# A change to a kernel

A Trainium2 kernel in raw Bass. Each change is traced through the code before it is run; then its result is given, and at the end why.

## The inputs

From the reference program:

~~~python
kernel_name = 'mk_adaln_ffn_d2_seqx_r4_989cb8'
~~~

The reference program's inputs, by name, type and shape:

~~~text
x: float32 [32, 64, 1024]
itok_B_8_3872: int32 [32]
itok_B_14_62: int32 [32]
L0_cond_log_dt: float32 [64]
L0_cond_C: float32 [64, 64, 2]
L0_cond_log_A_real: float32 [64, 64]
L0_cond_A_imag: float32 [64, 64]
L0_cond_D: float32 [64]
L0_ffn_qweight: int32 [8, 1024, 32]
L0_ffn_lut4: float32 [1024, 16]
L0_ffn_lut8: float32 [1024, 256]
L0_ffn_bias: float32 [1024]
L1_cond_W: float32 [1024, 1024]
L1_cond_b: float32 [1024]
L1_cond_lora_A: float32 [64, 1024, 16]
L1_cond_lora_B: float32 [64, 1024, 16]
L1_ffn_W: float32 [1024, 1024]
L1_ffn_b: float32 [1024]
L1_ffn_A: float32 [1024, 32]
L1_ffn_Bmat: float32 [32, 1024]
L1_ffn_LiMEs: float32 [8, 32]
~~~

## The kernel

This version passes the check below. Parts that the changes do not touch are left out, as marked.

~~~python
from contextlib import ExitStack
import numpy as np
import concourse.bass as bass
from concourse import mybir
F32 = mybir.dt.float32
BF16 = mybir.dt.bfloat16
F32R = mybir.dt.float32r
I32 = mybir.dt.int32
I16 = mybir.dt.int16
U8 = mybir.dt.uint8
ALU = mybir.AluOpType
ACT = mybir.ActivationFunctionType
AX = mybir.AxisListType
P = 128
B, H, L = 32, 64, 1024
T = B * H
KC = L // P
N = 64
NQ = H // 4
TC = 512
NCH = T // TC
R0, R1_, E = 16, 32, 8
BC = TC // H
EST_T = 64.0
LORA_SCALE = 2.0
DELTA_SCALE = 0.5
TWO_PI = 6.283185
MAGIC = 12582912.0
KPAD = P + L
A17 = 17
LW = 3 * A17 + 1
SPLITS = ((0, 3), (3, 6), (6, 8))
NPAIR = 4
# ... lines 34 to 50 left out
def build_kernel(nc, a, out):
    k_pad = nc.dram_tensor("k_pad", (H, KPAD), F32).ap()
    code_lo = nc.dram_tensor("code_lo", (L, L), U8).ap()
    lut_parts = nc.dram_tensor("lut_parts", (L, 16 * LW), BF16).ap()
    x1_store = nc.dram_tensor("x1_store", (NCH, P, KC, TC), F32).ap()
    high_rows = nc.dram_tensor("high_rows", (T,), U8).ap()
    ctx = ExitStack()
    with ctx:
        ctx.enter_context(nc.allow_non_contiguous_dma(reason="biases and the skip weights: a few KB, once"))
        def sb(name, shape, dt):
            return ctx.enter_context(nc.sbuf_tensor(name, shape, dt))
        def sem(name):
            return ctx.enter_context(nc.semaphore(name))
# ... lines 64 to 75 left out
        with ExitStack() as layer0:
            w01 = layer0.enter_context(nc.sbuf_tensor("w01", [P, 2 * KC * L], F32))
            w2 = layer0.enter_context(nc.sbuf_tensor("w2", [P, KC * L], F32))
        hi_lo = sb("hi_lo", [P, 2 * KC * L], F32R)
        w_low = sb("w_low", [P, KC * L], F32R)
        ps = ctx.enter_context(nc.psum_tensor("ps", [P, 8, 512], F32))
        ident = cst[:, C_ID:C_ID + P]
        def cc(at, n=1):
            at = at if at < C_LORA else at - 512
            return cst[:, at:at + n]
# ... lines 86 to 127 left out
        w1t = w2[:, :].rearrange("p (k o) -> p k o", k=KC)
        mid = act[:, :, 0:T]
        w_hi = hi_lo[:, 0:KC * L].rearrange("p (k o) -> p k o", k=KC)
        w_lo = w_low[:, :].rearrange("p (k o) -> p k o", k=KC)
# ... lines 132 to 148 left out
        zp = r3[0:R1_, 0:T]
        bm = r3[0:R1_, T:T + L]
        wt = u[0:E, L:2 * L]
        stage = [v[:, TC * i:TC * i + TC] for i in range(2)]
        rows_out = tail.rearrange("p (t two) l -> p t two l", two=2)
        cst_in = sem("cst_in"); ssm_in = sem("ssm_in"); q_loaded = sem("q_loaded"); lut_loaded = sem("lut_loaded")
        len_in = sem("len_in"); d_in = sem("d_in"); bias_in = sem("bias_in")
        held = sem("held")
        dve = sem("dve"); pool = sem("pool")
        act_id = sem("act_id"); act_dup = sem("act_dup"); act_ex = sem("act_ex"); act_big = sem("act_big")
        act_code = sem("act_code"); pool_pow = sem("pool_pow"); pool_parts = sem("pool_parts"); act_shift = sem("act_shift")
        act_lo = sem("act_lo"); code_t_ready = sem("code_t_ready")
        dve_lo = sem("dve_lo"); dve_ssm = sem("dve_ssm"); dve_k = sem("dve_k")
        pe_dup = sem("pe_dup"); pe_code = sem("pe_code"); pe_k = sem("pe_k")
        masks_ready = sem("masks_ready"); p_ready = sem("p_ready"); qc_ready = sem("qc_ready")
        k_stored = sem("k_stored"); lo_stored = sem("lo_stored"); parts_stored = sem("parts_stored")
        xq_in = sem("xq_in"); toe_hi_in = sem("toe_hi_in"); toe_lo_in = sem("toe_lo_in"); conv_hi = sem("conv_hi"); rep_in = [sem("rep_in0"), sem("rep_in1")]; lp_in = sem("lp_in")
        xm_done = sem("xm_done"); lb_done = sem("lb_done"); oh_done = sem("oh_done")
        px_full = sem("px_full"); px_free = sem("px_free"); conv_done = sem("conv_done"); ys_done = sem("ys_done")
        sq_done = sem("sq_done"); unit_done = sem("unit_done");
        mux = [sem("mux%d" % n) for n in range(4)]; mux_free = sem("mux_free"); bits_done = sem("bits_done")
        high_done = sem("high_done"); high_out = sem("high_out"); high_in = sem("high_in"); xr_in = sem("xr_in")
        l0_full = sem("l0_full"); l0_free = sem("l0_free"); l0_sel = sem("l0_sel"); l0_pick = sem("l0_pick"); xt_full = sem("xt_full")
        xres_full = sem("xres_full"); w1_in = sem("w1_in"); w1_full = sem("w1_full"); w1_free = sem("w1_free")
        x1_out = sem("x1_out"); x1_in = sem("x1_in"); x_used = sem("x_used"); w_split = sem("w_split")
        split_hi = sem("split_hi"); split_lo = sem("split_lo"); w_rounded = sem("w_rounded")
        ids_in = sem("ids_in"); aw_in = sem("aw_in"); lmask_in = sem("lmask_in"); la_in = sem("la_in"); lbn_in = sem("lbn_in")
        aw_full = sem("aw_full"); aw_done = sem("aw_done"); bt_full = sem("bt_full"); bt_done = sem("bt_done")
        in_full = sem("in_full"); in_done = sem("in_done"); c_full = sem("c_full"); c_free = sem("c_free")
        zh_full = sem("zh_full"); zh_done = sem("zh_done")
        g_full = sem("g_full"); g_dve = sem("g_dve"); g_act = sem("g_act"); w2_in = [sem("w2_in%d" % n) for n in range(5)]
        w2_full = sem("w2_full"); w2_free = sem("w2_free"); bm_in = sem("bm_in")
        f_full = sem("f_full"); f_free = sem("f_free"); st_used = sem("st_used"); row_free = sem("row_free")
        out_done = sem("out_done")
        block = ctx.enter_context(nc.Block())
        @block.sync
        def _(sp):
            sp.dma_start(cst[:, 0:P], a["cst"][:, 0:P]).then_inc(cst_in, 16)
            sp.dma_start(cst[:, P:C_END - 512], a["cst"][:, 640:C_END]).then_inc(cst_in, 16)
            for b in range(8):
                sp.dma_start(q_in[:, :, b, :], a["L0_ffn_qweight"][b].rearrange("(o p) w -> p o w", p=P)
                             ).then_inc(q_loaded, 16)
            sp.dma_start(ids[:, :], a["itok_B_14_62"].rearrange("(one b) -> one b", one=1)).then_inc(ids_in, 16)
            sp.dma_start(frow, a["feature_rows"].partition_broadcast(P)).then_inc(len_in, 16)
            for hh in range(4):
                sp.dma_start(lens_i[32 * hh:32 * hh + 32, :],
                             a["itok_B_8_3872"].rearrange("(b one) -> b one", one=1)).then_inc(len_in, 16)
            sp.dma_start(lut_in, a["L0_ffn_lut8"].rearrange("(o p) (a b) -> p o a b", p=P, a=16)).then_inc(lut_loaded, 16)
            sp.dma_start(lut4_in, a["L0_ffn_lut4"].rearrange("(o p) b -> p o b", p=P)).then_inc(lut_loaded, 16)
# ... lines 198 to 211 left out
            toe_src = bass.AP(k_pad.tensor, 1, [[4 * KPAD, NQ], [1, P], [KPAD, 4], [1, L]])
            with sp.Fori(0, NQ) as q:
                sp.wait_ge(xm_done, q + 1)
                for hh in range(4):
                    sp.dma_start(xq[32 * hh:32 * hh + 32], x_h[bass.ds(q * 4 + hh, 1)].rearrange("h b l -> (h b) l")
                                 ).then_inc(xq_in, 16)
                sp.wait_ge(lo_stored, 16)
                for half in range(2):
                    sp.wait_ge(oh_done, q * 4 + 2 * half + 2)
                    sp.sem_inc(held, 1)
                    for g in range(4):
                        sp.dma_start(rep[half][:, g // 2, (g % 2) * L:(g % 2 + 1) * L],
                                     lo_rep[bass.ds(q, 1), 4 * half + g]
                                     ).then_inc(rep_in[half], 16)
                sp.wait_ge(parts_stored, 16)
                sp.wait_ge(lb_done, q * 4 + 4)
                sp.sem_inc(held, 1)
                sp.dma_start(lp, lp_src[bass.ds(q, 1)]).then_inc(lp_in, 16)
                sp.wait_ge(k_stored, 80)
                for part, sem_in, used in ((1, toe_hi_in, conv_hi), (0, toe_lo_in, conv_done)):
                    sp.wait_ge(used, q + 1)
                    for hh in range(4):
                        sp.dma_start(toe[:, hh, 512 * part:512 * part + 512],
                                     toe_src[bass.ds(q, 1), :, hh, 512 * part:512 * part + 512]).then_inc(sem_in, 16)
            sp.wait_ge(high_done, 1)
            for hh in range(4):
# ... lines 238 to 243 left out
            x_rows = a["x"].rearrange("b h l -> (b h) l").rearrange("(c t p) l -> c p t l", c=NCH, p=P)
            with sp.Fori(0, NCH) as c:
                sp.wait_ge(xt_full, c * 8 + 8)
                sp.dma_start(xrow, x_rows[bass.ds(c, 1)]).then_inc(xr_in, 16)
                for s in range(2):
                    sp.wait_ge(w1_full, c * 4 + 2 * s + 2)
                    sp.dma_start(w_in, a["L1_cond_W"].rearrange("(n p) i -> n p i", p=P)[bass.ds(c * 2 + s, 1)]
                                 ).then_inc(w1_in, 16)
            sp.wait_ge(w1_full, 4 * NCH + 2)
            sp.wait_ge(ids_in, 16)
            lora_a = a["L1_cond_lora_A"].rearrange("n (k p) r -> n p k r", p=P)
            lora_b = a["L1_cond_lora_B"].rearrange("n (k p) r -> n p k r", p=P)
            with sp.Fori(0, NCH) as c:
                sp.wait_ge(l0_free, c * 8 + 10)
                sp.dma_start(x1_store[bass.ds(c, 1)].rearrange("c p k t -> (c p) k t"),
                             act[:, :, bass.ds(c * TC, TC)]).then_inc(x1_out, 16)
                sp.wait_ge(in_full, c + 1)
                who = []
                for n in range(BC):
                    who.append(sp.value_load(ids[0:1, bass.ds(c * BC + n, 1)], min_val=0, max_val=63))
                    sp.dma_start(la[:, :, R0 * n:R0 * n + R0], lora_a[bass.ds(who[n], 1)]).then_inc(la_in, 16)
                sp.wait_ge(xt_full, 8 * NCH + 8)
                sp.wait_ge(in_done, c + 1)
                sp.sem_inc(held, 1)
                sp.dma_start(lmask, a["cst"][:, C_LORA:C_LORA + TC]).then_inc(lmask_in, 16)
                sp.wait_ge(bt_full, c * 2 + 2)
                for n in range(BC):
                    sp.dma_start(lbn[:, :, R0 * n:R0 * n + R0], lora_b[bass.ds(who[n], 1)]).then_inc(lbn_in, 16)
            for n in range(KC):
                if n == 0:
                    sp.wait_ge(l0_free, 8 * NCH + 2)
                if n == 4:
                    sp.wait_ge(in_full, NCH + 1)
                if n >= 5:
                    sp.wait_ge(w2_full, 2 * n - 8)
                sp.dma_start(w_in2[n % 5], a["L1_ffn_W"][P * n:P * n + P, :].rearrange("p (b l) -> p b l", b=2)
                             ).then_inc(w2_in[n % 5], 16)
                if n == 4:
                    sp.wait_ge(c_full, 8 * NCH)
                    sp.wait_ge(zh_full, NCH)
                    sp.dma_start(bm, a["L1_ffn_Bmat"]).then_inc(bm_in, 16)
            o_rows = out.rearrange("b h l -> (b h) l").rearrange("(c t p) (two l) -> c p t two l", c=NCH, p=P, two=2)
            sp.wait_ge(x1_out, 16 * NCH)
            with sp.Fori(0, NCH) as c:
                sp.wait_ge(split_lo, c * 8 + 8 * NCH + 8)
                sp.dma_start(mid[:, :, bass.ds(c * TC, TC)], x1_store[bass.ds(c, 1)].rearrange("c p k t -> (c p) k t")
                             ).then_inc(x1_in, 16)
                sp.wait_ge(row_free, c * 8 + 12)
                for t in range(4):
                    sp.dma_start(o_rows[bass.ds(c, 1), :, t], rows_out[:, t]).then_inc(out_done, 16)
            sp.wait_ge(out_done, 64 * NCH + 64)
        @block.gpsimd
        def _(pl):
            pl.sem_inc(xm_done, 1)
            pl.sem_inc(lb_done, 4)
            pl.memset(zeros, 0.0).then_inc(pool, 1)
            pl.memset(d_col, 0.0).then_inc(pool, 1)
            pl.memset(small[:, 8:136], 1.0).then_inc(pool, 1)
            pl.memset(small[0:R1_, 3:4], 0.0).then_inc(pool, 1)
            pl.wait_ge(pool, 4)
            for hh in range(4):
                pl.dma_start(d_col[32 * hh:32 * hh + 1, :],
                             a["L0_cond_D"].rearrange("(q hh) -> hh q", hh=4)[hh:hh + 1, :]).then_inc(d_in, 16)
            def over(row, ramp):
                return sm[:, row].unsqueeze(2).broadcast_to([P, H, 32]), ramp.unsqueeze(1).broadcast_to([P, H, 32])
            pl.wait_ge(cst_in, 32)
            pl.wait_ge(dve_ssm, 1)
            pl.tensor_tensor(tp[0], *over(3, cc(C_R32, 32)), ALU.mult).then_inc(pool_pow, 1)
            pl.tensor_tensor(tp[1], *over(3, cc(C_R1, 32)), ALU.mult).then_inc(pool_pow, 1)
            pl.wait_ge(lut_loaded, 32)
            lut_t = lut_in.rearrange("p o a b -> p o b a")
            count = [4]
            def link(*instructions):
                for ins in instructions:
                    ins.then_inc(pool, 1)
                count[0] += len(instructions)
                pl.wait_ge(pool, count[0])
            link(pl.memset(parts[:, :, :, 3 * A17:LW], 0.0))
            for part in range(3):
                high_part, low_part = (parts[:, :, :, A17 * part:A17 * part + 16],
                                       parts[:, :, :, A17 * part + 16:A17 * part + 17])
                link(pl.tensor_copy(high_part, lut_t), pl.tensor_copy(low_part, lut4_in.unsqueeze(3)))
                if part < 2:
                    link(pl.tensor_tensor(lut_t, lut_t, high_part, ALU.subtract),
                         pl.tensor_tensor(lut4_in.unsqueeze(3), lut4_in.unsqueeze(3), low_part, ALU.subtract))
            pl.sem_inc(pool_parts, 1)
            pl.wait_ge(act_big, 5)
            pl.tensor_tensor(tp[4], tp[4], tp[1], ALU.mult).then_inc(qc_ready, 1)
            pl.wait_ge(masks_ready, 1)
            pl.wait_ge(aw_full, 1)
            with pl.Fori(0, NQ) as q:
                pl.wait_ge(xq_in, q * 64 + 64)
                pl.wait_ge(px_full, q * 4 + 2)
                pl.tensor_tensor(xm.rearrange("p (c l) -> p c l", c=KC),
                                 xq.rearrange("p (c l) -> p c l", c=KC)[:, :, ::-1],
                                 mask_rev.rearrange("p (c l) -> p c l", c=KC), ALU.mult).then_inc(xm_done, 1)
                pl.wait_ge(lp_in, q * 16 + 16)
                for pr in range(NPAIR):
                    pl.wait_ge(unit_done, q * 12 + 3 * pr + 3)
                    for g in range(2):
                        ins = pl.tensor_tensor(
                            lb[pr % 2][:, g],
                            lp[:, 2 * pr + g, 0:3 * A17].rearrange("p (s a) -> p s a", s=3).unsqueeze(2)
                            .broadcast_to([P, 3, 8, A17]),
                            cc(C_OWN, 8).unsqueeze(1).unsqueeze(3).broadcast_to([P, 3, 8, A17]), ALU.mult)
                    ins.then_inc(lb_done, 1)
        @block.scalar
        def _(ac):
# ... lines 352 to 410 left out
            def take(q, u):
                pr, j = u // 3, u % 3
                ac.wait_ge(mux[3], q * 12 + u + 2)
                first, end = SPLITS[j]
                src = ps[:, 2 + 2 * j:4 + 2 * j, 0:A17 * 8 * (end - first)].rearrange(
                    "p g (k o a) -> p g k o a", a=A17, o=8)
                for w, row in ((wh, 0), (wl, 16)):
                    ins = ac.activation(
                        w[:, first:end, bass.ds(q * 64 + 16 * pr, 16)].rearrange("p k (g o) -> p g k o", g=2),
                        src[:, :, :, :, row], ACT.Copy)
                ins.then_inc(mux_free, 1)
            def masked_rows(q):
                for k in range(2):
                    ac.wait_ge(px_full, q * 4 + k + 5)
                    ac.activation(ut[:, 4 * k:4 * k + 4], ps[:, k].rearrange("p (c t) -> p c t", c=4), ACT.Copy
                                  ).then_inc(px_free, 1)
            def quad(q, last):
                for u in range(9):
                    take(q, u)
                ac.wait_ge(ys_done, q + 2)
                ac.activation(junk, ys, ACT.Square, accum_out=ssq[:, bass.ds(q, 1)]).then_inc(sq_done, 1)
                take(q, 9)
                for k in range(2):
                    ac.wait_ge(px_full, q * 4 + k + 7)
                    dst = act[:, 4 * k:4 * k + 4, TC:TC + T].rearrange("p c (b h) -> p c b h", b=B)
                    ac.activation(dst[:, :, :, bass.ds(q * 4, 4)],
                                  ps[:, k].rearrange("p (c hh b) -> p c b hh", c=4, hh=4), ACT.Copy
                                  ).then_inc(px_free, 1)
                take(q, 10)
                if not last:
                    masked_rows(q + 1)
                take(q, 11)
# ... lines 443 to 447 left out
            masked_rows(0)
            with ac.Fori(0, NQ - 1) as q:
                quad(q, False)
            quad(NQ - 1, True)
            ac.wait_ge(mux[3], 12 * NQ + 1)
            ac.wait_ge(unit_done, 12 * NQ + 6)
            with ac.Fori(0, NCH) as c:
                for m in range(KC):
                    ac.wait_ge(xt_full, c * 8 + m + 9)
                    ac.wait_ge(l0_free, c * 8 + m + 1)
                    ac.activation(xres[m % 2], ps[:, 4 + m % 2, :], ACT.Copy).then_inc(xres_full, 1)
                    if m in (1, 5):
                        for b in range(2):
                            ac.wait_ge(w1_full, c * 4 + m // 2 + b + 3)
                            ac.activation(w1t[:, 4 * b:4 * b + 4, bass.ds(c * 256 + P * (m // 4), P)],
                                          ps[:, 6 + b].rearrange("p (k o) -> p k o", k=4), ACT.Copy
                                          ).then_inc(w1_free, 1)
            def split(chunk, seq):
                for k in range(KC):
                    ac.wait_ge(x_used, seq * 8 + k + 1)
                    ac.activation(x_hi[:, k], act[:, k, bass.ds(chunk * TC, TC)], ACT.Copy).then_inc(split_hi, 1)
            ac.wait_ge(l0_free, 8 * NCH + 2)
            split(0, 0)
            for m in range(KC):
                ac.activation(w_hi[:, :, P * m:P * m + P], w1t[:, :, P * m:P * m + P], ACT.Copy).then_inc(w_rounded, 1)
            def cond(c, last):
                for b in range(2):
                    ac.wait_ge(bt_full, c * 2 + b + 3)
                    ac.activation(lbt[:, TC * b:TC * b + TC], ps[:, 4 + b, :], ACT.Copy).then_inc(bt_done, 1)
                ac.wait_ge(x1_out, c * 16 + 16)
                for m in range(KC):
                    if m == KC - 1:
                        split(0 if last else c + 1, c + 1)
                    ac.wait_ge(c_full, c * 8 + m + 1)
                    ac.activation(mid[:, m, bass.ds(c * TC, TC)], ps[:, m % 4, :], ACT.Identity,
                                  bias=bias[:, KC + m:KC + m + 1]).then_inc(c_free, 1)
                ac.wait_ge(zh_full, c + 1)
                ac.activation(zh[:, bass.ds(c * TC, TC)], ps[0:R1_ + E, 7, :], ACT.Identity, bias=zbias
                              ).then_inc(zh_done, 1)
            with ac.Fori(0, NCH - 1) as c:
                cond(c, False)
            cond(NCH - 1, True)
            def w2_rows(n):
                for b in range(2):
                    ac.wait_ge(w2_full, 2 * n + b + 1)
                    ac.activation(w_hi[:, 4 * b:4 * b + 4, P * n:P * n + P],
                                  ps[:, 4 + 2 * (n % 2) + b].rearrange("p (k o) -> p k o", k=4), ACT.Copy
                                  ).then_inc(w_rounded, 1)
            for n in range(5):
                w2_rows(n)
            ac.wait_ge(g_dve, 11)
            ac.activation(gs[2], gs[1], ACT.Exp).then_inc(g_act, 1)
            for n in range(5, KC):
                w2_rows(n)
            ac.wait_ge(g_dve, 23)
            ac.activation(gs[4], gs[0], ACT.Exp, scale=-2.0).then_inc(g_act, 1)
            for b in range(2):
                ac.wait_ge(g_full, 4 + b)
                ac.activation(wt[:, TC * b:TC * b + TC], ps[0:E, 6 + b, :], ACT.Copy).then_inc(g_act, 1)
            def ffn(c, last):
                for m in range(KC):
                    if m == 6 and not last:
                        split(c + 1, c + NCH + 1)
                    ac.wait_ge(st_used, c * 8 + m + 3)
                    if m == 0:
                        ac.wait_ge(out_done, c * 64 + 64)
                    ac.activation(rows_out[:, :, m // 4, P * (m % 4):P * (m % 4) + P],
                                  ps[:, 4 + m % 4].rearrange("p (t o) -> p t o", t=4), ACT.Copy).then_inc(row_free, 1)
            with ac.Fori(0, NCH - 1) as c:
                ffn(c, False)
            ffn(NCH - 1, True)
        @block.tensor
        def _(pe):
            pe.sem_inc(conv_done, 1)
            pe.sem_inc(conv_hi, 1)
            pe.sem_inc(px_full, 4)
            pe.sem_inc(x_used, 8)
            pe.sem_inc(in_full, 1)
            pe.sem_inc(bt_full, 2)
            pe.sem_inc(unit_done, 6)
            pe.wait_ge(cst_in, 32)
            pe.wait_ge(act_dup, 4)
            for s in range(4):
                mm = pe.transpose(ps[:, 0, 64 * s:64 * s + 64], dup[:, s].rearrange("p d n -> p (d n)"),
# ... lines 532 to 548 left out
            for h in range(H):
                r = 32 * (h % 4)
                mm = pe.matmul(ps[r:r + 32, 1, 32 * (h // 4):32 * (h // 4) + 32], tp[2][:, h], tp[4][:, h],
                               start=(h < 4), stop=True, skip_group_check=True)
            mm.then_inc(pe_k, 1)
            def unit(q, u):
# ... lines 555 to 558 left out
                pe.wait_ge(mux_free, q * 12 + u + 1)
                first, end = SPLITS[j]
                for k in range(first, end):
                    at = A17 * 8 * (k - first)
                    for g in range(2):
                        for part in range(3):
                            mm = pe.matmul(ps[:, 2 + 2 * j + g, at:at + A17 * 8], oh[pr % 2][:, g, k * P:k * P + P],
                                           lb[pr % 2][:, g, part].rearrange("p o a -> p (o a)"), start=(part == 0),
                                           stop=(part == 2), skip_group_check=True)
                mm.then_inc(unit_done, 1)
            def transposes(src, q, batch):
                pe.wait_ge(px_free, q * 4 + batch + 1)
                for c in range(4):
                    k = 4 * (batch % 2) + c
                    mm = pe.transpose(ps[:, batch % 2, c * P:c * P + P], src[:, k * P:k * P + P], ident)
                mm.then_inc(px_full, 1)
            def convolve(bank, j):
                lo = max(512 * bank, P * j)
                for hh in range(4):
                    mm = pe.matmul(ps[32 * hh:32 * hh + 32, bank, lo - 512 * bank:512], ut[:, j, 32 * hh:32 * hh + 32],
                                   toe[:, hh, lo - P * j:512 * bank + 512 - P * j],
                                   start=(j == 0), stop=(j == 4 * bank + 3), skip_group_check=True)
                return mm
            after = {0: ((1, 0),), 1: ((1, 1),), 2: ((1, 2),), 3: ((1, 3),), 4: ((1, 4),), 5: ((1, 5),),
                     6: ((1, 6), (1, 7)), 7: ((0, 0), (0, 1)), 8: ((0, 2), (0, 3))}
            def quad(q, last):
                for u in range(3 * NPAIR):
# ... lines 586 to 597 left out
                    if u == 10:
                        pe.wait_ge(ys_done, q + 2)
                        transposes(ys, q, 2)
                        transposes(ys, q, 3)
                if not last:
                    pe.wait_ge(xm_done, q + 3)
                    transposes(xm, q + 1, 0)
# ... lines 605 to 609 left out
            transposes(xm, 0, 1)
            with pe.Fori(0, NQ - 1) as q:
                quad(q, False)
            quad(NQ - 1, True)
            pe.sem_inc(xt_full, 8)
            pe.sem_inc(w1_full, 2)
            pe.wait_ge(mux_free, 12 * NQ + 3)
            pe.wait_ge(px_free, 4 * NQ + 2)
            with pe.Fori(0, NCH) as c:
                for m in range(KC):
                    def products():
                        pe.wait_ge(l0_free, c * 8 + m + 1)
                        for bank, w in ((m % 2, wl), (2 + m % 2, wh)):
                            for k in range(KC):
                                mm = pe.matmul(ps[:, bank, :], w[:, k, P * m:P * m + P],
                                               act[:, k, bass.ds(c * TC + TC, TC)], start=(k == 0), stop=(k == KC - 1))
                        mm.then_inc(l0_full, 1)
                    def x_rows():
                        pe.wait_ge(xres_full, c * 8 + m + 1)
                        for t in range(4):
                            mm = pe.transpose(ps[:, 4 + m % 2, P * t:P * t + P], xrow[:, t, P * m:P * m + P], ident)
                        mm.then_inc(xt_full, 1)
# ... lines 632 to 647 left out
            def product(bank, m, seq, split_wait):
                for k in range(KC):
                    if m == 0:
                        split_wait(seq * 8 + k + 1)
                    for part, (w, x) in enumerate(((w_hi, x_hi), (w_hi, x_lo), (w_lo, x_hi))):
                        mm = pe.matmul(ps[:, bank, :], w[:, k, P * m:P * m + P], x[:, k], start=(k == 0 and part == 0),
                                       stop=False)
                    if m == KC - 1:
                        mm.then_inc(x_used, 1)
            with pe.Fori(0, NCH) as c:
                pe.wait_ge(l0_free, c * 8 + 10)
                pe.wait_ge(la_in, c * 128 + 128)
                pe.wait_ge(in_done, c + 1)
                for k in range(KC):
                    mm = pe.matmul(ps[:, 6, :], la[:, k], act[:, k, bass.ds(c * TC, TC)], start=(k == 0),
                                   stop=(k == KC - 1))
                mm.then_inc(in_full, 1)
# ... lines 665 to 671 left out
                for m in range(KC):
                    pe.wait_ge(c_free, c * 8 + m + 1)
                    pe.wait_ge(w_split, m + 1)
                    product(m % 4, m, c, lambda n: pe.wait_ge(split_lo, n))
                    if m == 0:
                        pe.wait_ge(bt_done, c * 2 + 4)
                        pe.wait_ge(in_done, c + 2)
                    pe.matmul(ps[:, m % 4, :], lbt[:, P * m:P * m + P], inter, start=False, stop=True
                              ).then_inc(c_full, 1)
                pe.wait_ge(zh_done, c + 1)
                for k in range(KC):
                    pe.wait_ge(c_free, c * 8 + k + 5)
                    pe.sem_inc(held, 1)
                    mm = pe.matmul(ps[0:R1_ + E, 7, :], aw[:, k, :], mid[:, k, bass.ds(c * TC, TC)], start=(k == 0),
                                   stop=(k == KC - 1))
                mm.then_inc(zh_full, 1)
            def w2_rows(n):
                pe.wait_ge(w2_in[n % 5], 16 * (n // 5) + 16)
                for b in range(2):
                    if n >= 2:
                        pe.wait_ge(w2_free, 2 * n + b - 3)
                    for k in range(4):
                        mm = pe.transpose(ps[:, 4 + 2 * (n % 2) + b, P * k:P * k + P],
                                          w_in2[n % 5][:, b, P * k:P * k + P], ident)
                    mm.then_inc(w2_full, 1)
            w2_rows(0)
            pe.wait_ge(zh_done, NCH + 1)
            anchors = zh.rearrange("r (n two) -> r n two", two=2)[:, :, 1]
            for g in range(8):
                pe.matmul(ps[:, 0, E * g:E * g + E], anchors[0:R1_, P * g:P * g + P], lim_sb[:, R1_:R1_ + E],
                          start=True, stop=True, skip_group_check=True)
            for g in range(8):
                mm = pe.matmul(ps[:, 3, E * g:E * g + E], anchors[R1_:R1_ + E, P * g:P * g + P],
                               cst[R1_:R1_ + E, R1_:R1_ + E], start=True, stop=True, skip_group_check=True)
            mm.then_inc(g_full, 1)
            w2_rows(1)
            pe.wait_ge(g_dve, 2)
            pe.transpose(ps[0:2, 1, 0:P], g1[0][:, 0:2], ident).then_inc(g_full, 1)
            w2_rows(2)
            pe.wait_ge(g_dve, 5)
            pe.matmul(ps[:, 2, 0:2], ones[0:2, :], g1[2][0:2, 0:2], start=True, stop=True).then_inc(g_full, 1)
            for n in range(3, KC):
                w2_rows(n)
            def weights(c, m):
                pe.wait_ge(f_free, c * 8 + m + 1)
                product(m % 4, m, c + NCH, lambda n: pe.wait_ge(split_lo, n))
            def experts(c, m):
                pe.matmul(ps[:, m % 4, :], bm[:, P * m:P * m + P], zp[:, bass.ds(c * TC, TC)], start=False,
                          stop=True).then_inc(f_full, 1)
            def rows(c, m):
                pe.wait_ge(f_free, c * 8 + m + 5)
                pe.wait_ge(row_free, c * 8 + m + 1)
                for t in range(4):
                    mm = pe.transpose(ps[:, 4 + m % 4, P * t:P * t + P], stage[m % 2][:, P * t:P * t + P], ident)
                mm.then_inc(st_used, 1)
            pe.sem_inc(st_used, 2)
            pe.wait_ge(w2_free, 16)
            pe.wait_ge(g_dve, 6)
            weights(0, 0)
            pe.wait_ge(g_dve, 30)
            for g in range(8):
                mm = pe.transpose(ps[0:E, 6 + g // 4, P * (g % 4):P * (g % 4) + P], gs[5][:, g], ident)
                if g % 4 == 3:
                    mm.then_inc(g_full, 1)
            weights(0, 1)
            pe.wait_ge(g_act, 4)
            for b in range(2):
                mm = pe.matmul(ps[0:R1_, 4 + b, :], lim_sb[0:E, 0:R1_], wt[:, TC * b:TC * b + TC], start=True, stop=True)
            mm.then_inc(g_full, 1)
            weights(0, 2)
            pe.wait_ge(bm_in, 16)
            pe.wait_ge(g_dve, 32)
            for m in range(3):
                experts(0, m)
            for m in range(3, KC):
                weights(0, m)
                if m == 3:
                    rows(0, 0)
                    rows(0, 1)
                else:
                    rows(0, m - 2)
                experts(0, m)
            rows(0, KC - 2)
            with pe.Fori(1, NCH) as c:
                for m in range(KC):
                    weights(c, m)
                    experts(c, m)
                    if m:
                        rows(c, m - 1)
                    else:
                        rows(c - 1, KC - 1)
            rows(NCH - 1, KC - 1)
        @block.vector
        def _(ve):
            count = [0]
            def link(ins):
                count[0] += 1
                ins.then_inc(dve, 1)
                ve.wait_ge(dve, count[0])
            ve.sem_inc(oh_done, 4)
            ve.sem_inc(f_free, 4)
            ve.sem_inc(ys_done, 1)
            ve.sem_inc(mux[3], 1)
# ... lines 775 to 782 left out
            def over(row, ramp):
                return sm[:, row].unsqueeze(2).broadcast_to([P, H, 32]), ramp.unsqueeze(1).broadcast_to([P, H, 32])
# ... lines 785 to 858 left out
            def quad(q, last):
# ... lines 860 to 868 left out
                def level(step, u):
                    pr, j = u // 3, u % 3
                    first, end = SPLITS[j]
                    w = (8, 4, 2, 1)[step]
                    rows = ps[:, 2 + 2 * j:4 + 2 * j, 0:A17 * 8 * (end - first)].rearrange(
                        "p g (ko a) -> p g ko a", a=A17)
                    if step:
                        ve.wait_ge(mux[step - 1], q * 12 + u + 1)
                    else:
                        ve.wait_ge(unit_done, q * 12 + u + 7)
                    ve.sem_inc(held, 1)
                    m = byte[:, 3 - step, 2 * pr:2 * pr + 2, 8 * first:8 * end]
                    ve.copy_predicated(rows[:, :, :, 0:w], m.unsqueeze(3).broadcast_to([P, 2, 8 * (end - first), w]),
                                       rows[:, :, :, w:2 * w]).then_inc(mux[step], 1)
                for u in range(3 * NPAIR):
# ... lines 884 to 887 left out
                    if u:
                        level(3, u - 1)
                    if u % 3 == 2 and (u < 6 or not last):
                        pr = u // 3
                        nxt = (pr + 2) % 4
# ... lines 893 to 902 left out
                level(3, u)
            with ve.Fori(0, NQ - 1) as q:
                quad(q, False)
            quad(NQ - 1, True)
            ve.wait_ge(sq_done, NQ + 1)
            ve.tensor_scalar(high[:, :], ssq[:, :], EST_T * EST_T, None, ALU.is_gt).then_inc(high_done, 1)
            ve.sem_inc(l0_free, 2)
            ve.wait_ge(high_in, 16)
            with ve.Fori(0, NCH) as c:
                ve.wait_ge(l0_free, c * 8 + 2)
                ve.tensor_copy(high_now, high_all[:, bass.ds(c * TC, TC)]).then_inc(l0_pick, 1)
                for m in range(KC):
                    if m == 0:
                        ve.wait_ge(l0_pick, c + 1)
                    ve.wait_ge(l0_full, c * 8 + m + 1)
                    ve.sem_inc(held, 1)
                    ve.copy_predicated(ps[:, m % 2, :], high_now, ps[:, 2 + m % 2, :]).then_inc(l0_sel, 1)
                    ve.wait_ge(l0_sel, c * 8 + m + 1)
                    ve.wait_ge(xres_full, c * 8 + m + 3)
                    ve.scalar_tensor_tensor(act[:, m, bass.ds(c * TC, TC)], ps[:, m % 2, :], bias[:, m:m + 1],
                                            xres[m % 2], ALU.add, ALU.add).then_inc(l0_free, 1)
            ve.sem_inc(in_done, 1)
            def split(chunk, seq):
                for k in range(KC):
                    ve.wait_ge(split_hi, seq * 8 + k + 1)
                    ve.tensor_tensor(x_lo[:, k], act[:, k, bass.ds(chunk * TC, TC)], x_hi[:, k].bitcast(F32),
                                     ALU.subtract).then_inc(split_lo, 1)
            def projections(c):
                ve.wait_ge(in_full, c + 2)
                ve.wait_ge(lmask_in, c * 16 + 16)
                ve.tensor_tensor(inter, ps[:, 6, :], lmask, ALU.mult).then_inc(in_done, 1)
            split(0, 0)
            for m in range(KC):
                ve.wait_ge(w_rounded, m + 1)
                block_m = w1t[:, :, P * m:P * m + P]
                ve.tensor_tensor(w_lo[:, :, P * m:P * m + P], block_m, w_hi[:, :, P * m:P * m + P].bitcast(F32),
                                 ALU.subtract).then_inc(w_split, 1)
                if m == 1:
                    projections(0)
            split(1, 1)
            with ve.Fori(1, NCH - 1) as c:
                projections(c)
                split(c + 1, c + 1)
            projections(NCH - 1)
            split(0, NCH)
            def w2_rows(n):
                for b in range(2):
                    ve.wait_ge(w_rounded, KC + 2 * n + b + 1)
                    at = (slice(None), slice(4 * b, 4 * b + 4), slice(P * n, P * n + P))
                    ve.tensor_tensor(w_lo[at], ps[:, 4 + 2 * (n % 2) + b].rearrange("p (k o) -> p k o", k=4),
                                     w_hi[at].bitcast(F32), ALU.subtract).then_inc(w2_free, 1)
            def step(ins):
                gate[0] += 1
                ins.then_inc(g_dve, 1)
                ve.wait_ge(g_dve, gate[0])
            gate = [0]
            wide = lambda x: x.unsqueeze(2).broadcast_to([P, 8, E])
            w2_rows(0)
            ve.wait_ge(g_full, 1)
            step(ve.tensor_copy(gt.rearrange("p s g e -> p s (g e)"), ps[:, 0:4:3, 0:64]))
            step(ve.tensor_reduce(g1[0][:, 0:2], gt, AX.XY, ALU.max, apply_absolute_value=True))
            w2_rows(1)
            ve.wait_ge(g_full, 2)
            step(ve.tensor_reduce(g1[1][0:2, 0:1], ps[0:2, 1, 0:P], AX.X, ALU.max))
            step(ve.tensor_scalar(g1[1][0:2, 1:2], g1[1][0:2, 0:1], 1e-6, None, ALU.max))
            step(ve.tensor_scalar(g1[2][0:2, 0:2], cst[0:2, 0:2], g1[1][0:2, 1:2], None, ALU.mult))
            w2_rows(2)
            ve.wait_ge(g_full, 3)
            step(ve.reciprocal(g1[3][:, 0:2], ps[:, 2, 0:2]))
            step(ve.tensor_scalar(g1[3][:, 2:4], g1[3][:, 0:2], 0.5, None, ALU.mult))
            step(ve.tensor_scalar(gs[0], gt[:, 0], g1[3][:, 2:3], None, ALU.mult))
            step(ve.scalar_tensor_tensor(gs[0], gt[:, 1], g1[3][:, 3:4], gs[0], ALU.mult, ALU.add))
            step(ve.tensor_reduce(g1[4], gs[0], AX.X, ALU.max))
            step(ve.tensor_tensor(gs[1], gs[0], wide(g1[4]), ALU.subtract))
            w2_rows(3)
            w2_rows(4)
            ve.wait_ge(g_act, 1)
            step(ve.tensor_reduce(g1[5], gs[2], AX.X, ALU.add))
            step(ve.reciprocal(g1[6], g1[5]))
            step(ve.tensor_tensor(gs[1], gs[2], wide(g1[6]), ALU.mult))
            for g in range(8):
                step(ve.max(gs[3][:, g], gs[1][:, g]))
            step(ve.tensor_tensor(gs[0], gs[1], wide(gs[3][:, :, 1]), ALU.subtract))
            for n in range(5, KC):
                w2_rows(n)
            ve.wait_ge(g_act, 2)
            step(ve.tensor_scalar(gs[4], gs[4], 1.0, None, ALU.add))
            step(ve.reciprocal(gs[4], gs[4]))
            step(ve.tensor_tensor(gs[2], gs[1], gs[4], ALU.mult))
            step(ve.tensor_reduce(g1[7], gs[2], AX.X, ALU.add))
            step(ve.tensor_scalar(g1[8], g1[7], 1e-9, None, ALU.add))
            step(ve.reciprocal(g1[9], g1[8]))
            step(ve.tensor_tensor(gs[5], gs[2], wide(g1[9]), ALU.mult))
            ve.wait_ge(g_full, 6)
            for b in range(2):
                step(ve.scalar_tensor_tensor(
                    zp[:, 2 * TC * b:2 * TC * b + 2 * TC].rearrange("r (n two) -> r n two", two=2),
                    zh[0:R1_, 2 * TC * b:2 * TC * b + 2 * TC].rearrange("r (n two) -> r n two", two=2), DELTA_SCALE,
                    ps[0:R1_, 4 + b, :].unsqueeze(2).broadcast_to([R1_, TC, 2]), ALU.mult, ALU.mult))
            def ffn(c, last):
                ve.wait_ge(x1_in, c * 16 + 16)
                for m in range(KC):
                    ve.wait_ge(f_full, c * 8 + m + 1)
                    ve.wait_ge(st_used, c * 8 + m + 1)
                    ve.scalar_tensor_tensor(stage[m % 2], ps[:, m % 4, :], bias[:, 2 * KC + m:2 * KC + m + 1],
                                            mid[:, m, bass.ds(c * TC, TC)], ALU.add, ALU.add).then_inc(f_free, 1)
                    if m == 6 and not last:
                        split(c + 1, c + NCH + 1)
            with ve.Fori(0, NCH - 1) as c:
                ffn(c, False)
            ffn(NCH - 1, True)
_INPUTS = ["x", "itok_B_8_3872", "itok_B_14_62", "L0_cond_log_dt", "L0_cond_C", "L0_cond_log_A_real", "L0_cond_A_imag",
           "L0_cond_D", "L0_ffn_qweight", "L0_ffn_lut4", "L0_ffn_lut8", "L0_ffn_bias", "L1_cond_W", "L1_cond_b",
           "L1_cond_lora_A", "L1_cond_lora_B", "L1_ffn_W", "L1_ffn_b", "L1_ffn_A", "L1_ffn_Bmat", "L1_ffn_LiMEs"]
def kernel(**inputs):
    import concourse.bacc as bacc
    from concourse.bass_utils import run_bass_kernel_spmd
    nc = bacc.Bacc("TRN2", target_bir_lowering=False, num_devices=1)
    arrays = {name: np.ascontiguousarray(inputs[name]) for name in _INPUTS}
    arrays["cst"], arrays["feature_rows"] = shape_constants()
    aps = {name: nc.dram_tensor("in_" + name, x.shape, mybir.dt.from_np(x.dtype), kind="ExternalInput").ap()
           for name, x in arrays.items()}
    out = nc.dram_tensor("out_rows", (B, H, L), F32, kind="ExternalOutput").ap()
    build_kernel(nc, aps, out)
    result = run_bass_kernel_spmd(nc, [{"in_" + name: x for name, x in arrays.items()}], core_ids=[0])
    return result.results[0]["out_rows"]
~~~

## The check

Each version is built for the chip and then run in the instruction-level simulator with its race detector on. The run must end, and the outputs must be finite and agree with the reference within bounds. A version can fail by a data race, a semaphore race, a deadlock, NaN or inf, wrong values, a read of memory that it has not written, or a refusal by the build. The simulator fills memory that was never written with NaN and refuses most reads of bytes that still belong to an earlier tile.

## Change 1, to the kernel above

~~~diff
--- before.py
+++ after.py
@@ -170,7 +170,7 @@
         high_done = sem("high_done"); high_out = sem("high_out"); high_in = sem("high_in"); xr_in = sem("xr_in")
         l0_full = sem("l0_full"); l0_free = sem("l0_free"); l0_sel = sem("l0_sel"); l0_pick = sem("l0_pick"); xt_full = sem("xt_full")
         xres_full = sem("xres_full"); w1_in = sem("w1_in"); w1_full = sem("w1_full"); w1_free = sem("w1_free")
-        x1_out = sem("x1_out"); x1_in = sem("x1_in"); x_used = sem("x_used"); w_split = sem("w_split")
+        x1_out = sem("x1_out"); x1_in = [sem("x1_in%d" % k) for k in range(KC)]; x_used = sem("x_used"); w_split = sem("w_split")
         split_hi = sem("split_hi"); split_lo = sem("split_lo"); w_rounded = sem("w_rounded")
         ids_in = sem("ids_in"); aw_in = sem("aw_in"); lmask_in = sem("lmask_in"); la_in = sem("la_in"); lbn_in = sem("lbn_in")
         aw_full = sem("aw_full"); aw_done = sem("aw_done"); bt_full = sem("bt_full"); bt_done = sem("bt_done")
@@ -283,14 +283,24 @@
                     sp.wait_ge(zh_full, NCH)
                     sp.dma_start(bm, a["L1_ffn_Bmat"]).then_inc(bm_in, 16)
             o_rows = out.rearrange("b h l -> (b h) l").rearrange("(c t p) (two l) -> c p t two l", c=NCH, p=P, two=2)
-            sp.wait_ge(x1_out, 16 * NCH)
-            with sp.Fori(0, NCH) as c:
-                sp.wait_ge(split_lo, c * 8 + 8 * NCH + 8)
-                sp.dma_start(mid[:, :, bass.ds(c * TC, TC)], x1_store[bass.ds(c, 1)].rearrange("c p k t -> (c p) k t")
-                             ).then_inc(x1_in, 16)
+            def residual(c, first):
+                for k in range(KC):
+                    sp.wait_ge(split_lo, c * 8 + 8 * NCH + k + 1)
+                    if not first:
+                        sp.wait_ge(f_free, c * 8 + k - 3)
+                    sp.sem_inc(held, 1)
+                    sp.dma_start(mid[:, k, bass.ds(c * TC, TC)],
+                                 x1_store[bass.ds(c, 1), :, k].rearrange("c p t -> (c p) t")).then_inc(x1_in[k], 16)
+            def results(c):
                 sp.wait_ge(row_free, c * 8 + 12)
                 for t in range(4):
                     sp.dma_start(o_rows[bass.ds(c, 1), :, t], rows_out[:, t]).then_inc(out_done, 16)
+            sp.wait_ge(x1_out, 16 * NCH)
+            residual(0, True)
+            with sp.Fori(0, NCH - 1) as c:
+                residual(c + 1, False)
+                results(c)
+            results(NCH - 1)
             sp.wait_ge(out_done, 64 * NCH + 64)
         @block.gpsimd
         def _(pl):
@@ -497,13 +507,14 @@
                 w2_rows(n)
             ac.wait_ge(g_dve, 11)
             ac.activation(gs[2], gs[1], ACT.Exp).then_inc(g_act, 1)
-            for n in range(5, KC):
-                w2_rows(n)
+            w2_rows(5)
             ac.wait_ge(g_dve, 23)
             ac.activation(gs[4], gs[0], ACT.Exp, scale=-2.0).then_inc(g_act, 1)
             for b in range(2):
                 ac.wait_ge(g_full, 4 + b)
                 ac.activation(wt[:, TC * b:TC * b + TC], ps[0:E, 6 + b, :], ACT.Copy).then_inc(g_act, 1)
+            w2_rows(6)
+            w2_rows(7)
             def ffn(c, last):
                 for m in range(KC):
                     if m == 6 and not last:
@@ -710,7 +721,7 @@
             w2_rows(2)
             pe.wait_ge(g_dve, 5)
             pe.matmul(ps[:, 2, 0:2], ones[0:2, :], g1[2][0:2, 0:2], start=True, stop=True).then_inc(g_full, 1)
-            for n in range(3, KC):
+            for n in range(3, 6):
                 w2_rows(n)
             def weights(c, m):
                 pe.wait_ge(f_free, c * 8 + m + 1)
@@ -725,24 +736,29 @@
                     mm = pe.transpose(ps[:, 4 + m % 4, P * t:P * t + P], stage[m % 2][:, P * t:P * t + P], ident)
                 mm.then_inc(st_used, 1)
             pe.sem_inc(st_used, 2)
-            pe.wait_ge(w2_free, 16)
             pe.wait_ge(g_dve, 6)
+            pe.wait_ge(w2_free, 2)
             weights(0, 0)
+            pe.wait_ge(w2_free, 12)
             pe.wait_ge(g_dve, 30)
             for g in range(8):
                 mm = pe.transpose(ps[0:E, 6 + g // 4, P * (g % 4):P * (g % 4) + P], gs[5][:, g], ident)
                 if g % 4 == 3:
                     mm.then_inc(g_full, 1)
+            w2_rows(6)
             weights(0, 1)
+            pe.wait_ge(w2_free, 14)
             pe.wait_ge(g_act, 4)
             for b in range(2):
                 mm = pe.matmul(ps[0:R1_, 4 + b, :], lim_sb[0:E, 0:R1_], wt[:, TC * b:TC * b + TC], start=True, stop=True)
             mm.then_inc(g_full, 1)
+            w2_rows(7)
             weights(0, 2)
             pe.wait_ge(bm_in, 16)
             pe.wait_ge(g_dve, 32)
             for m in range(3):
                 experts(0, m)
+            pe.wait_ge(w2_free, 16)
             for m in range(3, KC):
                 weights(0, m)
                 if m == 3:
@@ -983,8 +999,7 @@
             for g in range(8):
                 step(ve.max(gs[3][:, g], gs[1][:, g]))
             step(ve.tensor_tensor(gs[0], gs[1], wide(gs[3][:, :, 1]), ALU.subtract))
-            for n in range(5, KC):
-                w2_rows(n)
+            w2_rows(5)
             ve.wait_ge(g_act, 2)
             step(ve.tensor_scalar(gs[4], gs[4], 1.0, None, ALU.add))
             step(ve.reciprocal(gs[4], gs[4]))
@@ -993,17 +1008,19 @@
             step(ve.tensor_scalar(g1[8], g1[7], 1e-9, None, ALU.add))
             step(ve.reciprocal(g1[9], g1[8]))
             step(ve.tensor_tensor(gs[5], gs[2], wide(g1[9]), ALU.mult))
+            w2_rows(6)
             ve.wait_ge(g_full, 6)
             for b in range(2):
                 step(ve.scalar_tensor_tensor(
                     zp[:, 2 * TC * b:2 * TC * b + 2 * TC].rearrange("r (n two) -> r n two", two=2),
                     zh[0:R1_, 2 * TC * b:2 * TC * b + 2 * TC].rearrange("r (n two) -> r n two", two=2), DELTA_SCALE,
                     ps[0:R1_, 4 + b, :].unsqueeze(2).broadcast_to([R1_, TC, 2]), ALU.mult, ALU.mult))
+            w2_rows(7)
             def ffn(c, last):
-                ve.wait_ge(x1_in, c * 16 + 16)
                 for m in range(KC):
                     ve.wait_ge(f_full, c * 8 + m + 1)
                     ve.wait_ge(st_used, c * 8 + m + 1)
+                    ve.wait_ge(x1_in[m], c * 16 + 16)
                     ve.scalar_tensor_tensor(stage[m % 2], ps[:, m % 4, :], bias[:, 2 * KC + m:2 * KC + m + 1],
                                             mid[:, m, bass.ds(c * TC, TC)], ALU.add, ALU.add).then_inc(f_free, 1)
                     if m == 6 and not last:
~~~

### Trace

1. Hunks in order.
 - `x1_in` becomes eight semaphores.
 - sync: the loop becomes `residual(c, first)`, eight DMAs into `mid[:, k, chunk]` gated by `split_lo` and `f_free`, plus `results(c)`; `residual(c + 1)` precedes `results(c)`.
 - scalar: `w2_rows(5)` stays between the two Exps, while `w2_rows(6)` and `(7)` follow the `wt` copies.
 - tensor: `w2_rows` 3 to 5 come first; 6 and 7 move between `weights(0, 0..2)`; the `w2_free` waits become 2, 12, 14 and 16.
 - vector: `w2_rows(5)` before `g_act` 2, 6 after `gs[5]`, 7 after `zp`. The `x1_in[m]` wait moves inside the m loop.

2. Semaphore count and shapes. Seven semaphores are added; the printed declarations then come to 112, against the 256 on the core, of which some are reserved. `mid[:, k, ds]` is [128, 512], and `x1_store[ds(c,1), :, k]` becomes [1, 128, 512], then [128, 512]. Both are F32 and the operands match.

3. Can a residual DMA overwrite `mid` that is still read? For c=0, k=0 the wait is `split_lo` ≥ 8·NCH+1 = 65. `split(0, NCH)` on vector is the ninth split, so its increments are 65 to 72. Increment 65+k follows vector's read of `act[:, k]`, which itself waited for `split_hi`, that is, scalar's read. Chunk 0's earlier reader, the `zh` matmul, is covered by sync's own `wait_ge(zh_full, NCH)`. For c=1, k=7 the value is 8+64+8 = 80, the last of `split(1, NCH+1)`. For c=7 it is 56+64+8 = 128, the last of `split(7, 15)`. Each slice is released by its own read.

4. Does the store to DRAM precede the loads? `sp.wait_ge(x1_out, 16 * NCH)` stands before `residual(0, True)`, and the Trainium skill's DMA page says only the full count means the data landed. The full total of eight DMAs is awaited, so yes.

5. Can two DMAs meet one `x1_in[k]` wait? Vector waits for c·16+16 and the DMA for c+1 would raise it further. `f_free` starts at 4, and `(c, m)` brings it to 8c+m+5. `residual(1)`, k=0 waits for 8−3 = 5, which is (0,0) done; k=7 waits for 12, which is (0,7). At c=7, k=7 the value is 60, which is (6,7). The tensor op that increments follows the wait, so the next increment is ordered behind it. The wait also demands the full 16 per trip.

6. Does putting `residual(c+1)` before `results(c)` close a cycle? `residual(1)` needs `split(1, NCH+1)`, made in `ffn(0)` at m=6, and `f_free` 12. Scalar reaches that split after rows 0 to 5; PE issues rows(0,5) after `weights(0,7)`, which supplies `x_used`. None of these needs `results(0)`: scalar's `wait_ge(out_done, c * 64 + 64)` in `ffn(0)` asks 64, while sync's closing total 64·NCH+64 implies a 64 start. `ffn(1)` asks 128, from `results(0)`, which needs `row_free` 12. That takes rows(0,7), issued after `experts(1,0)`; its `weights(1,0)` needs only the split of chunk 1. The same holds at c=6. The last `results(7)` follows the loop. No cycle appears.

7. `weights(0, 0)` with `w2_free` ≥ 2. `w2_rows(n)` fills `w_hi`/`w_lo` columns P·n to P·n+127 for k 0 to 3 and 4 to 7, two increments per n. Column block m=0 therefore needs n=0 only: 2. Later blocks are different bytes. Bank 0 was read by the first `g_dve` step, and `g_dve` ≥ 6 covers the `ps[:, 2, 0:2]` reciprocal, so banks 0 to 3 are released.

8. `g_dve` numbers: 6 reciprocal, 11 the subtract, 12 to 14, 15 to 22 the eight max steps, 23 the subtract, 24 to 30 up to `gs[5]`, 31 and 32 `zp`. `w2_rows` does not advance `gate`, so the constants 11, 23, 30 and 32 stay right.

9. Gate transposes into banks 6 and 7. Their previous user is n=5 (4+2·1+b). `w2_free` ≥ 12 means vector subtracted both halves, after scalar had copied them by `w_rounded`. Then `w2_rows(6)` on PE writes banks 4 and 5; its waits 9 and 10 mean n=4 was released. Scalar reads banks 6 and 7 meanwhile: other banks, no collision.

10. `lim_sb` matmuls into banks 4 and 5 wait for `w2_free` 14, so n=6 is drained by scalar and vector, and for `g_act` 4, so `wt` is whole. `w2_rows(7)` then overwrites banks 6 and 7, whose last readers are the `wt` copies counted by that same `g_act` 4. Vector's `zp` reads banks 4 and 5 after `g_full` 6, while PE writes 6, 7 and 2.

11. Could the four orders lock? PE's 12 needs vector `w2_rows(5)`, needing scalar `w2_rows(5)`, which stands before scalar's wait for `g_dve` 23. `g_act` 2 releases vector to 30. PE posts `g_full` 4 and 5, scalar copies `wt`, then takes n=6; PE already issued `w2_rows(6)`. Vector does n=6 (14), PE posts `g_full` 6 and issues n=7. Vector finishes `zp`, and n=7 gives 16. PE's `weights(0,1)` and `(0,2)` read n=1 and 2, below 12. `wait_ge(w2_free, 16)` stands ahead of `weights(0, 3)`. Progress is complete.

12. `rows(0, 0)` writes bank 4 and `rows(0, 2)` bank 6. `g_dve` 32 and `w2_free` 16 have both been met by PE by then.

13. `w_in2` reloads: n=6 uses slot 1 after `w2_full` 4, n=7 slot 2 after 6, and PE waits for 32 on each. PE now reads slots 1 and 2 after `wt`, and slot 2 possibly beside `zp`. The definition of `w_in2` is left out, so whether a slot shares bytes with `u` or `r3` cannot be read here. `stage` and `rows_out` are written only after `f_full`, which follows PE's read of n=7 in program order.

14. Vector's three waits before `scalar_tensor_tensor`: at m=0 the earlier code already reached that instruction behind three waits; each is on a producer shown above.

15. Weighing. Banks, counts and loop order close. The riskiest new access is `w2_rows(7)` into banks 6 and 7, closed by `pe.wait_ge(g_act, 4)` with `w2_free` 14. The remaining doubt is the unseen placement of `w_in2`, which would give a data race. The forecast is that the version passes.

Verdict before the run: it passes the check (chance of passing: 79 in 100).

### Result

The version passed the check.

## Why change 1 passed

A near version failed with a semaphore race:

~~~text
SemaphoreRace: SP (I-621) increments semaphore 175:x1_in7 from 16 to 32 and is not ordered after DVE (I-5363)'s wait for it >= 16, which can be met by SP (I-492) (incremented it to 16) and also by this update: on hardware the wait may pass after either.
~~~

From that version to this one:

~~~diff
--- before.py
+++ after.py
@@ -284,7 +284,9 @@
                     sp.dma_start(bm, a["L1_ffn_Bmat"]).then_inc(bm_in, 16)
             o_rows = out.rearrange("b h l -> (b h) l").rearrange("(c t p) (two l) -> c p t two l", c=NCH, p=P, two=2)
-            def residual(c):
+            def residual(c, first):
                 for k in range(KC):
                     sp.wait_ge(split_lo, c * 8 + 8 * NCH + k + 1)
+                    if not first:
+                        sp.wait_ge(f_free, c * 8 + k - 3)
                     sp.sem_inc(held, 1)
                     sp.dma_start(mid[:, k, bass.ds(c * TC, TC)],
@@ -295,7 +297,7 @@
                     sp.dma_start(o_rows[bass.ds(c, 1), :, t], rows_out[:, t]).then_inc(out_done, 16)
             sp.wait_ge(x1_out, 16 * NCH)
-            residual(0)
+            residual(0, True)
             with sp.Fori(0, NCH - 1) as c:
-                residual(c + 1)
+                residual(c + 1, False)
                 results(c)
             results(NCH - 1)
~~~

The most fragile place is the reuse of `x1_in[k]`: the DMA for the next chunk raises the very semaphore on which vector's `ve.wait_ge(x1_in[m], c * 16 + 16)` may still be pending. The line that keeps it right is `sp.wait_ge(f_free, c * 8 + k - 3)`. `f_free` starts at 4 and instruction (c, m) takes it to 8c+m+5; `residual(c + 1, False)` waits for 8c+k+5, exactly vector's instruction (c, k), which stands behind the wait on `x1_in[k]`. So each increment from 16 to 32 comes after the wait for 16.

The near version had only the `split_lo` wait. Vector runs `split(c + 1, ...)` at `if m == 6`, after its instruction for m = 6 but before that for m = 7. `split_lo` therefore covers k = 0 to 6 and leaves k = 7 open. The message names exactly `x1_in7`: SP (I-621) raises it from 16 to 32, unordered after DVE (I-5363)'s wait for 16. The rule, from the message, is that an increment which could also meet a wait must be ordered after that wait or after the increments that the wait counted; here it is ordered after neither. `first` skips the line for chunk 0, which has no earlier trip.

On a chip. No chip run of this version is shown, and a pass in the simulator leaves that open.

The trace in hindsight. The forecast was right; step 5 decided it, giving the `f_free` line its true role. The trace took NCH as 8; `T // TC` is 2048/512 = 4.
Step 3: "8·NCH+1 = 65" is 33; "ninth split" is the fifth, 33 to 40; k=7 of chunk 1 gives 48, not "80"; the last chunk is 3, with 64, not "128".
Step 4: "eight DMAs" are four.
Step 5: "At c=7, k=7 the value is 60, which is (6,7)": at c=3 it is 28, (2,7).
Step 6: "holds at c=6" is c=2; "results(7)" is `results(3)`; and `weights(1,0)` needs not only the split but also `f_free` 9, which vector's (0,4) gives.
Step 13: "slots 1 and 2 after `wt`" holds for slot 2 only; `w2_rows(6)` reads slot 1 before `pe.wait_ge(g_act, 4)`, possibly beside the `wt` copies.
The ordering in step 5 survives these corrections. Step 6 inferred the start of `out_done`, which is not printed, from the printed closing total; the simulator met no hang. Step 13 left the placement of `w_in2` open; the simulator found no race there.

To carry over. When one DMA load is split into per-slice semaphores reused each trip, check for every slice that the next trip's increment is ordered after the consumer's wait or after the increments that this wait counted, including slices consumed after the event that releases the reload.
